# A change to a kernel

A Trainium2 kernel in raw Bass. Each change is traced through the code before it is run; then its result is given, and at the end why.

## The inputs

The reference program's inputs, by name, type and shape:

~~~text
L0_attn_x: float32 [4, 1024, 128]
L0_attn_in_proj_w: float32 [512, 128]
L0_attn_A_log: float32 [256, 16]
L0_attn_B_mat: float32 [256, 16]
L0_attn_C_mat: float32 [256, 16]
L0_attn_out_proj_w: float32 [128, 256]
L0_attn_ln_w: float32 [128]
L0_attn_ln_b: float32 [128]
L0_ffn_gate_w: float32 [128, 8]
L0_ffn_gate_b: float32 [8]
L0_ffn_w1: float32 [8, 128, 256]
L0_ffn_b1: float32 [8, 256]
L0_ffn_w2: float32 [8, 256, 128]
L0_ffn_b2: float32 [8, 128]
L1_attn_Wq: float32 [8, 128, 128]
L1_attn_Wk: float32 [8, 128, 128]
L1_attn_Wv: float32 [8, 128, 128]
L1_ffn_router_w: float32 [64, 128]
L1_ffn_correction_bias: float32 [64]
L1_ffn_up_w: float32 [64, 128, 64]
L1_ffn_down_w: float32 [64, 64, 128]
L1_ffn_shared_up_w: float32 [128, 256]
L1_ffn_shared_down_w: float32 [256, 128]
L2_attn_in_proj_w: float32 [512, 128]
L2_attn_conv_w: float32 [256, 1, 4]
L2_attn_conv_b: float32 [256]
L2_attn_x_proj_w: float32 [33, 256]
L2_attn_A_log: float32 [16]
L2_attn_D: float32 [256]
L2_attn_out_proj_w: float32 [128, 256]
L2_ffn_router_w: float32 [8, 128]
L2_ffn_W1: float32 [8, 128, 512]
L2_ffn_b1: float32 [8, 512]
L2_ffn_W2: float32 [8, 512, 128]
L2_ffn_b2: float32 [8, 128]
L3_attn_W_qkvb: float32 [3088, 128]
L3_attn_W_o: float32 [128, 1024]
L3_attn_ln_g: float32 [128]
L3_attn_ln_b: float32 [128]
L3_ffn_gate_w: float32 [128, 8]
L3_ffn_experts: float32 [8, 128, 128]
~~~

## The kernel

This version passes the check below. Parts that the changes do not touch are left out, as marked.

~~~python
import concourse.bass as bass
from concourse import mybir
from contextlib import ExitStack
F32 = mybir.dt.float32
BF16 = mybir.dt.bfloat16
U32 = mybir.dt.uint32
ALU = mybir.AluOpType
ACT = mybir.ActivationFunctionType
AX = mybir.AxisListType
P = 128
BATCH, SEQ, C = 4, 1024, 128
T = BATCH * SEQ
NT = T // P
# ... lines 14 to 19 left out
class Chain:
    def __init__(self, eng, sem, base=0):
        self.eng, self.sem, self.base, self.n = eng, sem, base, 0
    def link(self, ins):
        self.n += 1
        ins.then_inc(self.sem, 1)
        self.eng.wait_ge(self.sem, self.base + self.n)
def bcast(ap, n):
    return ap.unsqueeze(len(ap.shape)).to_broadcast(list(ap.shape) + [n])
class Stage:
    def __init__(self, nc, name):
        self.nc, self.name, self.ctx, self.sems = nc, name, ExitStack(), []
    def __enter__(self):
        return self
    def __exit__(self, *a):
        self.ctx.close()
        self.nc.clear_and_free_semaphores(self.sems)
        self.nc.all_engine_barrier()
    def sb(self, name, shape, dt=F32):
        return self.ctx.enter_context(self.nc.sbuf_tensor(f"{self.name}_{name}", shape, dt))
    def ps(self, name, shape=(P, 512), dt=F32):
        return self.ctx.enter_context(self.nc.psum_tensor(f"{self.name}_{name}", list(shape), dt))
    def sem(self, name):
        self.sems.append(self.nc.alloc_semaphore(f"{self.name}_{name}"))
        return self.sems[-1]
class Norm:
    def __init__(self, nc, s, X, XN, XT, ident, banks):
        self.nc, self.X, self.XN, self.XT, self.ident, self.banks = nc, X, XN, XT, ident, banks
# ... lines 48 to 100 left out
def mixer_and_top2(nc, X, XN, XT, ident, x_dram, in_proj_w, A_log, B_mat, C_mat, out_proj_w, ln_w, ln_b, gate_w, gate_b, w1, b1, w2, b2):
    DI, DS = B_mat.shape
# ... lines 103 to 107 left out
    HT = H // P
    NH = E * HT
# ... lines 110 to 130 left out
    with Stage(nc, "mix") as s:
# ... lines 132 to 143 left out
        S, G = (s.sb(n, [P, NSEG, SEQ]) for n in ("S", "G"))
# ... lines 145 to 164 left out
        lg, ex, rank, tmp = (s.sb(n, [P, TPB, E]) for n in ("lg", "ex", "rank", "tmp"))
# ... lines 166 to 171 left out
        pj, po, ph = ([s.ps(f"{n}{k}") for k in range(2)] for n in ("pj", "po", "ph"))
        acc, tr = s.ps("acc"), s.ps("tr")
        w_in, c_in, w_mm, w_copied, exp_ready, pj_mm, pj_used, scanned, y_ready = (s.sem(n) for n in (
            "w_in", "c_in", "w_mm", "w_copied", "exp_ready", "pj_mm", "pj_used", "scanned", "y_ready"))
        reach_ready, most_ready, out_mm, x_added, ch, fix, apart = (s.sem(n) for n in (
            "reach_ready", "most_ready", "out_mm", "x_added", "vector_chain", "fix", "apart"))
# ... lines 178 to 187 left out
        with nc.Block() as block:
# ... lines 189 to 488 left out
            def _(dve):
                c = Chain(dve, ch)
                tt, ts, stt, redu = nc.vector.tensor_tensor, nc.vector.tensor_scalar, nc.vector.scalar_tensor_tensor, nc.vector.tensor_reduce
                def correct(b, k, d):
# ... lines 493 to 496 left out
                    L = limS[:].rearrange("p k d -> p (k d)")[:, bass.ds(n, 1)]
# ... lines 498 to 688 left out
            def _(sp):
                for dst, src in ((wq, Wq), (wk, Wk), (wv, Wv)):
                    sp.dma_start(dst[:], src.rearrange("h e d -> e h d")).then_inc(w_in, 16)
# ... lines 692 to 820 left out
def moe_grouped(nc, X, XN, XT, ident, router_w, bias, up_w, down_w, shared_up, shared_down):
    E, I = router_w.shape[0], up_w.shape[2]
    G, TOPG, K = 8, 4, 8
# ... lines 824 to 836 left out
    with Stage(nc, "grp") as s:
# ... lines 838 to 846 left out
        m1, m2, cnt, rank, tmp = (s.sb(n, [P, TPG, G]) for n in ("m1", "m2", "cnt", "rank", "tmp"))
# ... lines 848 to 855 left out
        ph, lx, po, tr = ([s.ps(f"{n}{k}") for k in range(2)] for n in ("ph", "lx", "po", "tr"))
# ... lines 857 to 859 left out
        up_mm, relu_done, sq_done, h_done, down_mm, o_copied, tr_mm, x_added, ch = (s.sem(n) for n in (
# ... lines 861 to 864 left out
        with nc.Block() as block:
# ... lines 866 to 889 left out
            def _(pool):
                nc.gpsimd.memset(reset[:], 1.0).then_inc(made, 1)
                pool.wait_ge(made, 1)
                nc.gpsimd.memset(reset[:, :, 0:1], 0.0).then_inc(made, 1)
# ... lines 894 to 998 left out
            def _(dve):
# ... lines 1000 to 1003 left out
                def flat(a):
                    return a[:].rearrange("p t g -> p (t g)")
# ... lines 1006 to 1093 left out
def selective_scan(nc, X, XN, XT, ident, in_proj_w, conv_w, conv_b, x_proj_w, A_log, D, out_proj_w):
    DI, TAPS = conv_w.shape[0], conv_w.shape[2]
    CT = DI // P
    N = A_log.shape[0]
    PAD = TAPS - 1
    L = 64
# ... lines 1100 to 1103 left out
    ROW = 1 + 2 * N
    with Stage(nc, "ssm") as s:
# ... lines 1106 to 1118 left out
        after = s.sb("after", [P, P])
# ... lines 1120 to 1150 left out
        G = s.sb("G", [P, 2, GROUP])
# ... lines 1152 to 1156 left out
        acc = s.ps("acc")
# ... lines 1158 to 1167 left out
        E_ready, EB_ready, bc_mm, G_ready, sum_mm, Mt_ready, y_mm, y_ready, out_mm, x_added, ch, ach = (s.sem(n) for n in (
# ... lines 1169 to 1173 left out
        with nc.Block() as block:
            @block.sync
            def _(sp):
                sp.dma_start(wi[:], in_proj_w.rearrange("(k p) c -> p k c", p=P)).then_inc(w_in, 16)
                sp.dma_start(wx[:], x_proj_w).then_inc(w_in, 16)
                sp.dma_start(wo[:], out_proj_w).then_inc(w_in, 16)
                sp.dma_start(cw[:], conv_w.rearrange("(k p) a t -> p k (a t)", p=P)).then_inc(c_in, 16)
                sp.dma_start(cbias[:], conv_b.rearrange("(k p) -> p k", p=P)).then_inc(c_in, 16)
                sp.dma_start(Ds[:], D.rearrange("(k p) -> p k", p=P)).then_inc(c_in, 16)
                sp.dma_start(negA[:], A_log.rearrange("(a n) -> a n", a=1).to_broadcast([P, N])).then_inc(c_in, 16)
                for k in range(P // N):
                    sp.dma_start(negArow[k * N:(k + 1) * N], A_log.rearrange("(n a) -> n a", a=1)).then_inc(c_in, 16)
            @block.gpsimd
            def _(pool):
# ... lines 1188 to 1211 left out
                for part in range(3):
                    pool.wait_ge(made, 19 + 4 * part)
                    for h in range(HALF):
                        base = -(h * 4 * N + part * N)
                        nc.gpsimd.affine_select(out=selC[:, :, h * L:(h + 1) * L], in_=selC[:, :, h * L:(h + 1) * L], compare_op=ALU.not_equal, fill=1.0,
                                                base=base, pattern=[[-1, N], [0, L]], channel_multiplier=1).then_inc(made, 1)
                        nc.gpsimd.affine_select(out=selR[:, h], in_=selR[:, h], compare_op=ALU.not_equal, fill=1.0,
                                                base=base, pattern=[[0, P // N], [-1, N]], channel_multiplier=1).then_inc(made, 1)
# ... lines 1220 to 1242 left out
            def _(pe):
# ... lines 1244 to 1246 left out
                for k in range(CT):
                    nc.tensor.transpose(pj[1][:, k * P:(k + 1) * P], wo[:, k * P:(k + 1) * P], ident[:])
                    last = nc.tensor.transpose(sm[:, k * P:k * P + ROW], wx[:, k * P:(k + 1) * P], ident[0:ROW, 0:ROW])
# ... lines 1250 to 1255 left out
                def project(b):
                    for n in range(8):
# ... lines 1258 to 1263 left out
                        at = b * SEQ + half * GROUP
# ... lines 1265 to 1468 left out
            def _(dve):
# ... lines 1470 to 1552 left out
                def back(b):
                    par = b % 2
                    for k in range(CT):
                        for g in range(2):
                            m = b * 4 + k * 2 + g
                            at = slice(g * GROUP, (g + 1) * GROUP)
# ... lines 1559 to 1563 left out
                    for half in range(2):
                        t0 = b * TPB + half * TPG
# ... lines 1566 to 1578 left out
def capacity_route(nc, X, XN, XT, ident, router_w, idx, rows, capacity, prefetch):
    E = router_w.shape[0]
    with Stage(nc, "route") as s:
        rw = s.sb("rw", [E, C])
        rwT = s.sb("rwT", [P, E])
        lg, ex, rank, tmp, hot = (s.sb(n, [P, NT, E]) for n in ("lg", "ex", "rank", "tmp", "hot"))
        hot16 = s.sb("hot16", [P, NT, E], BF16)
        red, prob, keep = (s.sb(n, [P, NT, 1]) for n in ("red", "prob", "keep"))
        pb = s.sb("pb", [P, T])
        before = s.sb("before", [P, P])
# ... lines 1589 to 1607 left out
        ahead_ready, cnt_mm, cnt_ready, cntT_mm, ch = (s.sem(n) for n in (
# ... lines 1609 to 1611 left out
        with nc.Block() as block:
            @block.sync
            def _(sp):
                sp.dma_start(rw[:], router_w).then_inc(rw_in, 16)
                prefetch(sp)
            @block.gpsimd
            def _(pool):
                nc.gpsimd.memset(steep[:], 100.0).then_inc(steep_made, 1)
                nc.gpsimd.memset(before[:], LEAST).then_inc(made, 1)
                nc.gpsimd.iota(number[:], pattern=[[P, NT]], base=(E - 1) * capacity, channel_multiplier=1).then_inc(made, 1)
                for e in range(E):
                    nc.gpsimd.memset(first[:, e:e + 1], float((e - 1) * capacity)).then_inc(made, 1)
                pool.wait_ge(made, 2 + E)
                nc.gpsimd.affine_select(out=before[:], in_=before[:], compare_op=ALU.is_gt, fill=0.0, base=0,
                                        pattern=[[1, P]], channel_multiplier=-1).then_inc(made, 1)
# ... lines 1627 to 1696 left out
            def _(dve):
# ... lines 1698 to 1703 left out
                tt(lg[:], lg[:], red[:].to_broadcast([P, NT, E]), ALU.subtract).then_inc(shifted, 1)
                dve.wait_ge(exp_ready, 1)
                c.link(redu(red[:], ex[:], AX.X, ALU.add))
                nc.vector.reciprocal(prob[:], red[:]).then_inc(prob_ready, 1)
# ... lines 1708 to 1715 left out
                for i in range(NT):
                    a, b, p_i, to = i * P, (i + 1) * P, prob[:, i], ahead_of(i)
                    if i in ON_ACT:
                        wait_free(dve, i, ON_ACT)
                        stt(to[:, a:b], pb[:, a:b], p_i, before[:], ALU.subtract, ALU.is_lt).then_inc(diag_ready, 1)
# ... lines 1721 to 1726 left out
                    stt(to[:, a:b], pb[:, a:b], p_i, before[:], ALU.subtract, ALU.is_lt).then_inc(ahead_ready, 1)
# ... lines 1728 to 1741 left out
def moe_capacity(nc, X, XN, XT, ident, router_w, W1, b1, W2, b2):
    E, F = W1.shape[0], W1.shape[2]
    KT = F // P
    CAP = -(-T * 5 // (E * 4))
    TPE = CAP // P
    ROWS = (E - 1) * CAP
# ... lines 1748 to 1750 left out
    UNITS = [(0, g * TPG, TPG) for g in range(NG)]
# ... lines 1752 to 1754 left out
    with Stage(nc, "cap") as s:
# ... lines 1756 to 1764 left out
        def prefetch(sp):
            sp.dma_start(w1[:], W1.rearrange("e c f -> c e f")).then_inc(w_in, 16)
# ... lines 1767 to 1770 left out
            sp.dma_start(xs_dram[0:ROWS].rearrange("(a p) c -> p a c", p=P), zero[:]).then_inc(cleared, 16)
        with nc.Block() as block:
            @block.gpsimd
            def _(pool):
                nc.gpsimd.memset(zero[:], 0.0).then_inc(zeroed, 1)
                nc.gpsimd.iota(unused[:], pattern=[[P, (E - 1) * TPE]], base=T, channel_multiplier=1).then_inc(zeroed, 1)
                pool.wait_ge(zeroed, 2)
                nc.gpsimd.tensor_copy(zero[:, :, C], unused[:]).then_inc(zeroed, 1)
        capacity_route(nc, X, XN, XT, ident, router_w, idx, rows, CAP, prefetch)
        with Stage(nc, "experts") as s1:
# ... lines 1781 to 1794 left out
            def wait_stored(eng, U):
                if U < ND:
                    eng.wait_ge(stored[U % 4], 16 * (U // 4 + 1))
                else:
                    eng.wait_ge(put[U % 4], 16 * sum(n for V, (e, a, n) in enumerate(UNITS[:U + 1]) if V >= ND and V % 4 == U % 4))
            with nc.Block() as block:
                @block.gpsimd
                def _(pool):
                    pool.wait_ge(cleared, 16)
                    for i in range(NT):
                        nc.gpsimd.indirect_dma_start(xs_dram, bass.IndirectOffsetOnAxis(ap=idx[:, i:i + 1], axis=0), rows[:, i], None).then_inc(sent, 16)
                    pool.wait_ge(sent, 16 * NT)
                    for U in range(ND - 4, ND):
                        wait_stored(pool, U)
                    for U in range(ND, NU):
                        e, a, n = UNITS[U]
                        pool.wait_ge(place_ready, e)
                        pool.wait_ge(yo_ready, U + 1)
                        for t in range(n):
                            nc.gpsimd.indirect_dma_start(y_dram, bass.IndirectOffsetOnAxis(ap=place[:, e - 1, a + t:a + t + 1], axis=0),
                                                         yo[:, U % 4, t], None).then_inc(put[U % 4], 16)
                @block.sync
                def _(sp):
# ... lines 1818 to 1822 left out
                    def store(U):
                        e, a, n = UNITS[U]
                        r0 = a * P
                        sp.wait_ge(yo_ready, U + 1)
                        sp.dma_start(y_dram[r0:r0 + n * P].rearrange("(a p) c -> p a c", p=P), yo[:, U % 4, 0:n]).then_inc(stored[U % 4], 16)
# ... lines 1828 to 1837 left out
                    for g in range(NG):
                        r0 = g * GROUP
                        sp.dma_start(XN[:, g * TPG:(g + 1) * TPG], y_dram[r0:r0 + GROUP].rearrange("(a p) c -> p a c", p=P)).then_inc(back_in[g], 16)
# ... lines 1841 to 1892 left out
                def _(act):
                    act.wait_ge(w_in, 64)
                    for U, (e, a, n) in enumerate(UNITS):
                        for k in range(KT):
                            act.wait_ge(up_mm, U * KT + k + 1)
                            if k == 0 and U >= 2:
                                act.wait_ge(dn_mm, U - 1)
                            nc.scalar.activation(h[:, U % 2, k, 0:n * P], up[k % 2][:, 0:n * P], ACT.Relu,
                                                 bias=b1s[:, e * KT + k:e * KT + k + 1]).then_inc(relu_done, 1)
                        act.wait_ge(dn_mm, U + 1)
                        if U >= 2:
                            act.wait_ge(bk_mm, U - 1)
                        nc.scalar.activation(yT[:, U % 2, 0:n * P], dn[U % 2][:, 0:n * P], ACT.Identity, bias=b2s[:, e:e + 1]).then_inc(yT_ready, 1)
# ... lines 1906 to 1934 left out
def delta_rule(nc, X, XN, XT, ident, W_qkvb, W_o, ln_g, ln_b):
    S = BATCH
    D_ = 64
    NH = W_o.shape[1] // D_
    F = 2 * D_
    XP = D_ + 2
    JT = SEQ // P
    HQ = 4
    HD = NH * D_
    EPS = 1e-5
    SCALE = 1.0 / D_ ** 0.5
    UNIT_ROW = (0, 8, 13, 7)
    GROUPS, where = [], {}
    for s_ in range(S):
# ... lines 1949 to 1955 left out
    NORM = 16
    ROWS = NORM + 2 * S
    with Stage(nc, "delta") as s:
        wE = s.sb("wE", [P, 2, NH, XP])
        wv = s.sb("wv", [P, HD])
        wbT = s.sb("wbT", [P, NH])
        dots = s.sb("dots", [P, ROWS, JT, NH])
        h_dram = nc.dram_tensor("delta_h", [P, NT, C], F32).ap()
        h_out, h_in = s.sem("h_out"), s.sem("h_in")
        woT = s.sb("woT", [P, HD // P, C])
        with Stage(nc, "wload") as s1:
# ... lines 1967 to 1976 left out
            with nc.Block() as block:
                @block.sync
                def _(sp):
                    for part in range(3):
                        for h2 in range(2):
                            src = rows[:, part * D_:(part + 1) * D_, :].rearrange("(a g) o m -> g o a m", g=2)[h2]
                            sp.dma_start(wn[h2 * D_:(h2 + 1) * D_, part], src).then_inc(w_in, 16)
                    sp.dma_start(wbn[:], rows[:, 3 * D_, :]).then_inc(w_in, 16)
                    sp.dma_start(wo_n[:], W_o).then_inc(w_in, 16)
                    sp.dma_start(offset[:], ln_b.rearrange("(a c) -> a c", a=1).to_broadcast([P, C])).then_inc(offset_in, 16)
                    sp.wait_ge(norm.xn_ready, NT)
                    sp.dma_start(h_dram, XN[:]).then_inc(h_out, 16)
                @block.tensor
                def _(pe):
                    pe.wait_ge(w_in, 128)
                    for part in range(3):
                        for a in range(NCH):
                            last = nc.tensor.transpose(pw[part * 2 + a // 4][:, (a % 4) * P:(a % 4 + 1) * P], wn[:, part, a], ident[:])
                    nc.tensor.transpose(pw[6][:, 0:NH], wbn[:], ident[0:NH, 0:NH]).then_inc(w_mm, 1)
                    for a in range(NCH):
                        if a == 4:
                            pe.wait_ge(w_copied, 7)
                        last = nc.tensor.transpose(pw[7 if a < 4 else 0][:, (a % 4) * P:(a % 4 + 1) * P], wo_n[:, a * P:(a + 1) * P], ident[:])
                        if a % 4 == 3:
                            last.then_inc(w_mm, 1)
                    for g in range(NG):
                        norm.turn(pe, g)
                @block.scalar
                def _(act):
# ... lines 2006 to 2016 left out
                    nc.scalar.activation(wbT[:], pw[6][:, 0:NH], ACT.Copy).then_inc(w_copied, 1)
# ... lines 2018 to 2024 left out
                def _(dve):
                    norm.vector(dve)
                @block.gpsimd
                def _(pool):
                    pool.wait_ge(offset_in, 16)
                    for g in range(NG):
                        pool.wait_ge(norm.xn_ready, (g + 1) * TPG)
                        x = X[:, g * TPG:(g + 1) * TPG]
                        nc.gpsimd.tensor_tensor(x, x, offset[:].unsqueeze(1).to_broadcast([P, TPG, C]), ALU.add).then_inc(x_moved, 1)
                    pool.wait_ge(x_moved, NG)
        XTj = XT[:].rearrange("p (t j n) -> p t j n", t=S, j=JT)
        with Stage(nc, "dots") as s1:
# ... lines 2037 to 2043 left out
            UNITS = [(hq, rows) for hq in range(2) for rows in (FOLDED, SUMMED)]
            NU = len(UNITS)
            PB = 3
            ON_VECTOR = (3, 2)
# ... lines 2048 to 2059 left out
            def product(I, u, p):
                hq, rows = UNITS[u]
                s_, r0, i0, n = rows[p]
                hs = slice(hq * HQ, (hq + 1) * HQ)
                a0 = 2 * s_ + 1 + i0
                key = g[:, I % 2, 2 * s_:2 * s_ + 1, hs].to_broadcast([P, n, HQ, F])
# ... lines 2066 to 2075 left out
            with nc.Block() as block:
                @block.gpsimd
                def _(pool):
                    pool.wait_ge(h_out, 16)
                    for I in range(NI):
                        for u, p in PARTS:
                            s_, r0, i0, n = UNITS[u][1][p]
                            pool.wait_ge(g_ready, NF * I + 2 * s_ + 1 + i0 + n)
                            if p == 0:
                                wait_slot(pool, I, u)
                            dst, a, key = product(I, u, p)
                            nc.gpsimd.tensor_tensor(dst, a, key, ALU.mult).then_inc(pp_ready, 1)
# ... lines 2088 to 2122 left out
                def _(act):
# ... lines 2124 to 2131 left out
                    def clip(I, u, p):
                        wait_product(act, I, u, p)
                        s_, r0, i0, n = UNITS[u][1][p]
                        v_ = slot[(I * NU + u) % SLOTS][:, r0 + i0:r0 + i0 + n].rearrange("p n h f -> p (n h f)")
                        nc.scalar.activation(v_, v_, ACT.Relu).then_inc(relu_done, 1)
                    def sums(I, u, p):
# ... lines 2138 to 2142 left out
                        s_, r0, i0, n = rows[p]
                        for r in range(r0 + i0, r0 + i0 + n):
                            for h in range(HQ):
                                h0 = hh * HH + hq * HQ + h
                                v_ = slot[(I * NU + u) % SLOTS][:, r, h]
                                ins = nc.scalar.activation(v_, v_, ACT.Relu, accum_out=dots[:, 8 + r, j, h0:h0 + 1])
                        if p == 2:
                            ins.then_inc(summed, 1)
                    def keep_key(I):
                        hq, rows = UNITS[ON_VECTOR[0]]
                        s_ = rows[ON_VECTOR[1]][0]
                        act.wait_ge(g_ready, NF * I + 2 * s_ + 1)
                        if I:
                            act.wait_ge(vp_ready, I)
                        nc.scalar.activation(key_p[:].rearrange("p (h f) -> p h f", h=HQ), g[:, I % 2, 2 * s_, hq * HQ:(hq + 1) * HQ], ACT.Copy).then_inc(key_ready, 1)
# ... lines 2158 to 2184 left out
                def _(dve):
# ... lines 2186 to 2203 left out
                    def norms(I):
# ... lines 2205 to 2208 left out
                        redu(dots[:, NORM:NORM + NF, j, hh * HH:(hh + 1) * HH], g[:, I % 2], AX.X, ALU.add, apply_absolute_value=True).then_inc(n_ready, 1)
                    def collect(I, u):
# ... lines 2211 to 2216 left out
                        redu(dots[:, 0:8, j, h0:h0 + HQ], fold[:].rearrange("p (n h f) -> p n h f", h=HQ, f=FW),
# ... lines 2218 to 2221 left out
                    for I in range(NI):
# ... lines 2223 to 2229 left out
                        dst, a, key = product(I, *ON_VECTOR)
                        dve.wait_ge(key_ready, I + 1)
                        tt(dst, a, key_p[:].rearrange("p (a h f) -> p a h f", a=1, h=HQ).to_broadcast(list(a.shape)), ALU.mult).then_inc(vp_ready, 1)
                        norms(I + 1)
                    collect(NI - 1, 2)
# ... lines 2235 to 2330 stand in the diff
            lT = s1.sb("lT", [P, 2, HD // P, P])
            pv = [s1.ps(f"pv{k}") for k in range(2)]
            pt = [[s1.ps(f"pt{k}{h}") for h in range(2)] for k in range(2)]
            po, tr = s1.ps("po"), s1.ps("tr")
# ... lines 2335 to 2338 left out
            eps = s1.sb("eps", [P, 1])
            affine_in, consts, diag_ready, ach, turned, xnT_ready, y_mm, y_taken, xt_ready, fch = (s1.sem(n) for n in (
                "affine_in", "consts", "diag_ready", "act_chain", "turned", "xnT_ready", "y_mm", "y_taken", "xt_ready", "factor_chain"))
            std_ready, factors_ready, normed = ([s1.sem(f"{n}{k}") for k in range(2)] for n in ("std_ready", "factors_ready", "normed"))
            NN = JT * S
            LAST = NN + 9
            STATS, NORM, TURN, GAIN, NORM_2, TURN_2 = 4, 7, 8, 9, 11, 12
            def due(n, at):
                j, k = divmod(n - at, S)
                return j if k == 0 and 0 <= j < JT else None
            v_mm, v_ready, acc_first, part_ready, added, acc_ready, t_mm, lT_ready, out_mm, x_done = (s1.sem(n) for n in (
                "v_mm", "v_ready", "acc_first", "part_ready", "added", "acc_ready", "t_mm", "lT_ready", "out_mm", "x_done"))
            NPART = S * (S - 1) // 2
            with nc.Block() as block:
                @block.tensor
                def _(pe):
# ... lines 2355 to 2362 left out
                    def sums(j, t):
# ... lines 2364 to 2367 left out
                        for a in range(HD // P):
                            ins = nc.tensor.transpose(pt[t % 2][a // 4][:, (a % 4) * P:(a % 4 + 1) * P],
                                                      acc[:, n % 2].rearrange("p h d -> p (h d)")[:, a * P:(a + 1) * P], ident[:])
                        ins.then_inc(t_mm, 1)
                    def project(n):
# ... lines 2373 to 2378 left out
                        for a in range(HD // P):
                            nc.tensor.matmul(po[:, 0:C], lT[:, n % 2, a], woT[:, a], start=(a == 0), stop=False)
                        nc.tensor.matmul(po[:, 0:C], ident[:], XN[:, t * JT + j], start=False, stop=True).then_inc(out_mm, 1)
# ... lines 2382 to 2385 left out
                    def late(n):
                        j = due(n, TURN_2)
# ... lines 2388 to 2391 left out
                        j = due(n, TURN)
# ... lines 2393 to 2396 left out
                        j = due(n, GAIN)
                        if j is not None:
                            pe.wait_ge(xnT_ready, j + 1)
                            for t in range(S):
                                y = tr[:, t * P:(t + 1) * P]
# ... lines 2402 to 2407 stand in the diff
                    pe.wait_ge(diag_ready, 1)
                    for j in range(JT):
                        for t in range(S):
# ... lines 2411 to 2418 left out
                def _(act):
# ... lines 2420 to 2427 left out
                    def finish(n):
# ... lines 2429 to 2432 left out
                        nc.scalar.activation(XN[:, t * JT + j], po[:, 0:C], ACT.Copy, accum_out=total[:, 0, t:t + 1]).then_inc(x_done, 1)
                    def statistics(j, second, src):
                        c.link(nc.scalar.activation(negm[:, second], total[:, second], ACT.Copy, scale=-1.0 / C))
                        for t in range(S):
                            ins = nc.scalar.activation(square[:, t], src[:, t * JT + j], ACT.Square, bias=negm[:, second, t:t + 1],
                                                       accum_out=spread[:, second, t:t + 1])
                        c.link(ins)
                        nc.scalar.activation(dev[:, second], spread[:, second], ACT.Sqrt, bias=eps[:], scale=1.0 / C).then_inc(std_ready[second], 1)
                    def normalise(j, second, src):
                        act.wait_ge(factors_ready[second], j + 1)
                        for t in range(S):
                            ins = nc.scalar.activation(XN[:, t * JT + j], src[:, t * JT + j], ACT.Identity,
                                                       bias=move[:, second, t:t + 1], scale=rstd[:, second, t:t + 1])
                        ins.then_inc(normed[second], 1)
                    def late(n):
                        j = due(n, NORM_2)
                        if j is not None:
                            normalise(j, 1, X)
                        j = due(n, TURN_2)
                        if j is not None:
                            act.wait_ge(turned, 2 * j + 2)
                            nc.scalar.activation(XTj[:, :, j], tr[:].rearrange("p (t n) -> p t n", t=S), ACT.Copy).then_inc(xt_ready, 1)
                        j = due(n, STATS)
                        if j is not None:
                            act.wait_ge(x_done, S * (j + 1))
                            statistics(j, 0, XN)
                        j = due(n, NORM)
                        if j is not None:
                            normalise(j, 0, XN)
                        j = due(n, TURN)
                        if j is not None:
                            act.wait_ge(turned, 2 * j + 1)
                            nc.scalar.activation(xnT[:], tr[:], ACT.Copy).then_inc(xnT_ready, 1)
                        j = due(n, GAIN)
                        if j is not None:
                            act.wait_ge(y_mm, j + 1)
                            for t in range(S):
                                ins = nc.scalar.activation(X[:, t * JT + j], tr[:, t * P:(t + 1) * P], ACT.Copy, accum_out=total[:, 1, t:t + 1])
                            ins.then_inc(y_taken, 1)
# ... lines 2472 to 2477 stand in the diff
                    for j in range(JT):
                        for t in range(S):
                            n = j * S + t
# ... lines 2481 to 2489 left out
                    for n in range(NN, LAST + S):
                        finish(n - 1)
                        late(n)
# ... lines 2493 to 2498 stand in the diff
                    nc.gpsimd.memset(eps[:], LN_EPS).then_inc(consts, 1)
                @block.vector
                def _(dve):
                    tt = nc.vector.tensor_tensor
                    def factors(n):
                        for second, at in enumerate((NORM, NORM_2)):
                            j = due(n, at)
                            if j is not None:
# ... lines 2507 to 2512 stand in the diff
                    for j in range(JT):
                        for t in range(S):
                            n = j * S + t
# ... lines 2516 to 2518 left out
                            ins = tt(acc[:, n % 2], v[:, j % 2, 0], bcast(alpha[:, t, 0, j], D_), ALU.mult)
# ... lines 2520 to 2522 left out
                            for r in range(1, t + 1):
                                tt(part[:, r - 1], v[:, j % 2, r], bcast(alpha[:, t, r, j], D_), ALU.mult).then_inc(part_ready, 1)
                            for r in range(1, t + 1):
# ... lines 2526 to 2531 left out
                                ins = tt(acc[:, n % 2], acc[:, n % 2], part[:, r - 1], ALU.add)
# ... lines 2533 to 2536 left out
def sinkhorn_places(nc, XT, ident, gate_w, v, chosen, place, order_b, number, experts, w, w_in):
# ... lines 2538 to 2541 left out
    ROWS = BATCH * E
    EIGHT = 8
    with Stage(nc, "sink") as s:
# ... lines 2545 to 2551 left out
        left = s.sb("left", [ROWS, 2, SEQ])
        best = s.sb("best", [ROWS, TAKEN])
        spot = s.sb("spot", [ROWS, TAKEN], U32)
        spot_f = s.sb("spot_f", [ROWS, TAKEN])
        vt = [s.ps(f"vt{h}") for h in range(2)]
        lg, sums_, ct = s.ps("logits"), s.ps("sums"), s.ps("chosenT")
        gw_in, made, logits_mm, own_ready, sums_mm, vt_mm, left_ready, spot_ready, chosen_mm = (s.sem(n) for n in (
            "gw_in", "made", "logits_mm", "own_ready", "sums_mm", "vt_mm", "left_ready", "spot_ready", "chosen_mm"))
        best_ready, vp_ready, chosen_ready, ch = (s.sem(n) for n in ("best_ready", "vp_ready", "chosen_ready", "vector_chain"))
        with nc.Block() as block:
            @block.sync
            def _(sp):
                sp.dma_start(gw[:], gate_w).then_inc(gw_in, 16)
                sp.dma_start(w[:], experts.rearrange("e c f -> c e f")).then_inc(w_in, 16)
            @block.gpsimd
            def _(pool):
                nc.gpsimd.memset(ones[:], 1.0).then_inc(made, 1)
                for e in range(E):
                    nc.gpsimd.memset(number[:, e:e + 1], e + 1.0).then_inc(made, 1)
            @block.tensor
            def _(pe):
                pe.wait_ge(gw_in, 16)
                for i in range(NT):
                    last = nc.tensor.matmul(lg[:, i * E:(i + 1) * E], XT[:, i * P:(i + 1) * P], gw[:], start=True, stop=True)
                last.then_inc(logits_mm, 1)
                pe.wait_ge(made, 1)
                for it in range(ITERS):
                    pe.wait_ge(own_ready, it + 1)
                    nc.tensor.matmul(sums_[:, 0:ROWS], ones[:], own_sum[:].rearrange("p b e -> p (b e)"), start=True, stop=True).then_inc(sums_mm, 1)
                pe.wait_ge(vp_ready, 1)
                for t in range(TPB):
                    ins = nc.tensor.transpose(vt[t // TPG][0:ROWS, (t % TPG) * P:(t % TPG + 1) * P], vp[:, t].rearrange("p b e -> p (b e)"), ident[:])
# ... lines 2584 to 2586 left out
                nc.tensor.transpose(ct[:, 0:ROWS], spot_f[:], ident[0:ROWS, 0:ROWS]).then_inc(chosen_mm, 1)
            @block.scalar
            def _(act):
                for h in range(2):
                    act.wait_ge(vt_mm, h + 1)
                    nc.scalar.activation(left[:, 0, h * GROUP:(h + 1) * GROUP], vt[h][0:ROWS, :], ACT.Copy).then_inc(left_ready, 1)
            @block.vector
            def _(dve):
                c = Chain(dve, ch)
                tt, ts, redu = nc.vector.tensor_tensor, nc.vector.tensor_scalar, nc.vector.tensor_reduce
                dve.wait_ge(made, 1 + E)
                c.link(nc.vector.tensor_tensor_scan(place[:], ones[:, 0:1].to_broadcast([P, SEQ]), ones[:, 0:1].to_broadcast([P, SEQ]),
# ... lines 2599 to 2626 left out
                nc.vector.tensor_copy(chosen[:], ct[:, 0:ROWS]).then_inc(chosen_ready, 1)
                dve.wait_ge(chosen_ready, 1)
def sinkhorn_experts(nc, X, XN, XT, ident, out_dram, gate_w, experts):
    E = experts.shape[0]
    EPB = GROUP // C
    SETS = 3
    TPB = SEQ // P
    ROWS = BATCH * E
# ... lines 2635 to 2637 left out
    with Stage(nc, "exp") as s:
# ... lines 2639 to 2649 left out
        key, taken = (s.sb(n, [P, NT, E]) for n in ("key", "taken"))
        rowm = s.sb("rowm", [P, NT, 1])
        rk = s.ps("rank")
        po = [[s.ps(f"po{k}{h}") for h in range(E // EPB)] for k in range(SETS)]
        out_mm, vec_added, part_ready, pool_added, ch, fold, x_out, hit_ready, rank_mm, coef_ready = (s.sem(n) for n in (
            "out_mm", "vec_added", "part_ready", "pool_added", "vector_chain", "fold", "x_out", "hit_ready", "rank_mm", "coef_ready"))
        with nc.Block() as block:
            @block.sync
            def _(sp):
                for g in range(NG):
                    sp.wait_ge(vec_added, (g + 1) * TPG // 2)
                    sp.wait_ge(pool_added, (g + 1) * TPG // 2)
                    sp.dma_start(out_dram[:, g * TPG:(g + 1) * TPG], X[:, g * TPG:(g + 1) * TPG]).then_inc(x_out, 16)
                sp.wait_ge(x_out, 16 * NG)
# ... lines 2664 to 2696 left out
            def _(act):
                for k in range(NT // 2):
                    i = 2 * k + 1
                    act.wait_ge(coef_ready, i // TPB + 1)
                    act.wait_ge(out_mm, i + 1)
                    if k >= 2:
                        act.wait_ge(pool_added, k - 1)
                    for e in range(E):
                        ins = nc.scalar.activation(part[:, k % 2, e * C:(e + 1) * C], po[i % SETS][e // EPB][:, (e % EPB) * C:(e % EPB + 1) * C],
                                                   ACT.Identity, scale=coef[:, i, e:e + 1])
                    ins.then_inc(part_ready, 1)
            @block.gpsimd
            def _(pool):
                c = Chain(pool, fold)
                for k in range(NT // 2):
                    i = 2 * k + 1
                    pool.wait_ge(part_ready, k + 1)
                    w_ = E * C // 2
                    while w_ >= C:
                        c.link(nc.gpsimd.tensor_tensor(part[:, k % 2, 0:w_], part[:, k % 2, 0:w_], part[:, k % 2, w_:2 * w_], ALU.add))
                        w_ //= 2
                    nc.gpsimd.tensor_tensor(X[:, i], X[:, i], part[:, k % 2, 0:C], ALU.add).then_inc(pool_added, 1)
            @block.vector
            def _(dve):
# ... lines 2721 to 2727 left out
                def coefficients(b):
# ... lines 2729 to 2737 left out
                    tt(coef[:, own], key[:, own], v[:, own], ALU.mult).then_inc(coef_ready, 1)
# ... lines 2739 to 2757 left out
def program(nc, in_, out):
    s = Stage(nc, "all")
    with s:
        X = s.sb("x", [P, NT, C])
        XN = s.sb("xn", [P, NT, C])
        XT = s.sb("xt", [P, T])
# ... lines 2764 to 2769 left out
            def _(pool):
                nc.gpsimd.memset(ident[:], 0.0).then_inc(made, 1)
                pool.wait_ge(made, 1)
                nc.gpsimd.affine_select(out=ident[:], in_=ident[:], compare_op=ALU.not_equal, fill=1.0, base=0,
                                        pattern=[[-1, P]], channel_multiplier=1).then_inc(made, 1)
                pool.wait_ge(made, 2)
# ... lines 2776 to 2805 left out
~~~

## The check

Each version is built for the chip and then run in the instruction-level simulator with its race detector on. The run must end, and the outputs must be finite and agree with the reference within bounds. A version can fail by a data race, a semaphore race, a deadlock, NaN or inf, wrong values, a read of memory that it has not written, or a refusal by the build. The simulator fills memory that was never written with NaN and refuses most reads of bytes that still belong to an earlier tile. The race detector takes semaphore waits and drains, with what follows from them, as order. Queue order serves between TensorE's matmuls and transposes, except in the row-tile case below; on another engine it does not order a compute instruction's write after an earlier compute instruction's read, whatever the distance. It also counts as data races, when nothing orders them, two engines on one PSUM bank and 32-partition quadrant, reads included; two matmuls from different row tiles of one tiling mode into one bank and quadrant; and two Pool instructions in which different Q7 cores both read or both write the same 16 partitions, the cores being counted from each operand's start partition. A wait on an engine's compute instruction covers its earlier compute instructions. Most reads of SBUF or PSUM bytes last written under another tensor's name are refused, padding included.

## Change 1, to the kernel above

~~~diff
--- before.py
+++ after.py
@@ -2235,96 +2235,12 @@
                     dve.wait_ge(d_ready, 2 * NI)
                     dve.wait_ge(n_ready, NI)
         alpha = s.sb("alpha", [P, S, S, JT, NH])
-        with Stage(nc, "alg") as s1:
+        with Stage(nc, "out") as s1:
             W1 = JT * NH
-            beta = s1.sb("beta", [P, S, W1])
-            kd = s1.sb("kd", [P, S, W1])
-            den = s1.sb("den", [P, S, W1])
+            beta, kd, den = (s1.sb(n, [P, S, W1]) for n in ("beta", "kd", "den"))
             m = s1.sb("m", [P, S, S, W1])
-            tmp = s1.sb("tmp", [P, W1])
-            acc = s1.sb("acc", [P, W1])
-            pb = s1.ps("pb")
-            b_mm, b_ready, ch = s1.sem("b_mm"), s1.sem("b_ready"), s1.sem("vector_chain")
-            with nc.Block() as block:
-                @block.sync
-                def _(sp):
-                    sp.dma_start(XN[:], h_dram).then_inc(h_in, 16)
-                @block.tensor
-                def _(pe):
-                    for i in range(NT):
-                        last = nc.tensor.matmul(pb[:, i * NH:(i + 1) * NH], XT[:, i * P:(i + 1) * P], wbT[:], start=True, stop=True)
-                    last.then_inc(b_mm, 1)
-                @block.scalar
-                def _(act):
-                    act.wait_ge(b_mm, 1)
-                    nc.scalar.activation(beta[:].rearrange("p t w -> p (t w)"), pb[:], ACT.Sigmoid).then_inc(b_ready, 1)
-                @block.vector
-                def _(dve):
-                    c = Chain(dve, ch)
-                    tt, ts = nc.vector.tensor_tensor, nc.vector.tensor_scalar
-                    dve.wait_ge(b_ready, 1)
-                    c.link(nc.vector.memset(alpha[:], 0.0))
-                    def d(*key):
-                        return dots[:, where[key]].rearrange("p j h -> p (j h)")
-                    def mul(out, a, b):
-                        c.link(tt(out, a, b, ALU.mult))
-                    def add(out, a, b):
-                        c.link(tt(out, a, b, ALU.add))
-                    rows_ = dots[:, NORM:ROWS].rearrange("p t j h -> p (t j h)")
-                    c.link(nc.vector.reciprocal(rows_, rows_))
-                    def flat(rows_):
-                        return rows_.rearrange("p t j h -> p t (j h)")
-                    def scale_groups(of_queries, of_keys, keys):
-                        for step in range(2):
-                            for t0, n, s_, isq, r0 in GROUPS:
-                                rows_ = flat(dots[:, r0:r0 + 2 * n - 1:2])
-                                by = (of_queries if isq else of_keys)[:, t0:t0 + n] if step == 0 else keys[:, s_:s_ + 1].to_broadcast([P, n, W1])
-                                ins = tt(rows_, rows_, by, ALU.mult)
-                                ins.then_inc(ch, 1)
-                            c.n += len(GROUPS)
-                            dve.wait_ge(ch, c.base + c.n)
-                    nk = flat(dots[:, NORM:ROWS:2])
-                    nq = flat(dots[:, NORM + 1:ROWS:2])
-                    scale_groups(nq, nk, nk)
-                    c.link(nc.vector.memset(kd[:, 0], 1.0))
-                    for t in range(1, S):
-                        if t == 1:
-                            c.link(nc.vector.tensor_copy(kd[:, 1], d("k", 1, 0)))
-                        else:
-                            add(kd[:, t], d("k", t, 0), d("k", t, 1))
-                            if t == 3:
-                                add(kd[:, t], kd[:, t], d("k", t, 2))
-                    for t in range(S):
-                        if t == 0:
-                            c.link(nc.vector.tensor_copy(den[:, 0], d("q", 0, 0)))
-                        else:
-                            add(den[:, t], d("q", t, 0), d("q", t, 1))
-                            for s_ in range(2, t + 1):
-                                add(den[:, t], den[:, t], d("q", t, s_))
-                    mul(beta[:], beta[:], kd[:])
-                    c.link(ts(kd[:], kd[:], EPS, None, ALU.add))
-                    c.link(nc.vector.reciprocal(kd[:], kd[:]))
-                    c.link(ts(den[:], den[:], EPS, None, ALU.add))
-                    c.link(nc.vector.reciprocal(den[:], den[:]))
-                    c.link(ts(den[:], den[:], SCALE, None, ALU.mult))
-                    scale_groups(den, kd, kd)
-                    for t in range(S):
-                        c.link(nc.vector.tensor_copy(m[:, t, t], beta[:, t]))
-                        for r in range(t):
-                            mul(acc[:], d("k", t, r), m[:, r, r])
-                            for s_ in range(r + 1, t):
-                                mul(tmp[:], d("k", t, s_), m[:, s_, r])
-                                add(acc[:], acc[:], tmp[:])
-                            mul(acc[:], acc[:], beta[:, t])
-                            c.link(ts(m[:, t, r], acc[:], -1.0, None, ALU.mult))
-                    for t in range(S):
-                        for r in range(t + 1):
-                            a = alpha[:, t, r].rearrange("p j h -> p (j h)")
-                            mul(a, d("q", t, r), m[:, r, r])
-                            for s_ in range(r + 1, t + 1):
-                                mul(tmp[:], d("q", t, s_), m[:, s_, r])
-                                add(a, a, tmp[:])
-        with Stage(nc, "out") as s1:
+            tmp, low = s1.sb("tmp", [P, W1]), s1.sb("low", [P, W1])
+            b_mm, b_ready, ch = s1.sem("b_mm"), s1.sem("b_ready"), s1.sem("algebra_chain")
             v = s1.sb("v", [P, 2, S, NH, D_])
             acc = s1.sb("acc", [P, 2, NH, D_])
             part = s1.sb("part", [P, S - 1, NH, D_])
@@ -2402,6 +2318,9 @@
                                 nc.tensor.matmul(y, xnT[:, t * P:(t + 1) * P], diag[:], start=True, stop=False)
                                 ins = nc.tensor.matmul(y, ident[:], X[:, t * JT + j], start=False, stop=True)
                             ins.then_inc(y_mm, 1)
+                    for i in range(NT):
+                        last = nc.tensor.matmul(po[:, i * NH:(i + 1) * NH], XT[:, i * P:(i + 1) * P], wbT[:], start=True, stop=True)
+                    last.then_inc(b_mm, 1)
                     for t in range(S):
                         values(0, t)
                     pe.wait_ge(h_in, 16)
@@ -2472,6 +2391,8 @@
                             act.wait_ge(y_taken, j + 1)
                             statistics(j, 1, X)
                     c = Chain(act, ach)
+                    act.wait_ge(b_mm, 1)
+                    nc.scalar.activation(beta[:].rearrange("p t w -> p (t w)"), po[:], ACT.Sigmoid).then_inc(b_ready, 1)
                     act.wait_ge(consts, 1)
                     for t in range(S):
                         take(0, t)
@@ -2493,6 +2414,7 @@
                     act.wait_ge(xt_ready, JT)
                 @block.sync
                 def _(sp):
+                    sp.dma_start(XN[:], h_dram).then_inc(h_in, 16)
                     sp.dma_start(gain[:], ln_g.rearrange("(c a) -> c a", a=1)).then_inc(affine_in, 16)
                 @block.gpsimd
                 def _(pool):
@@ -2507,6 +2429,71 @@
                                 dve.wait_ge(std_ready[second], j + 1)
                                 c.link(nc.vector.reciprocal(rstd[:, second], dev[:, second]))
                                 tt(move[:, second], negm[:, second], rstd[:, second], ALU.mult).then_inc(factors_ready[second], 1)
+                    def algebra():
+                        c = Chain(dve, ch)
+                        ts = nc.vector.tensor_scalar
+                        def d(*key):
+                            return dots[:, where[key]].rearrange("p j h -> p (j h)")
+                        def mul(out, a, b):
+                            c.link(tt(out, a, b, ALU.mult))
+                        def add(out, a, b):
+                            c.link(tt(out, a, b, ALU.add))
+                        rows_ = dots[:, NORM:ROWS].rearrange("p t j h -> p (t j h)")
+                        c.link(nc.vector.reciprocal(rows_, rows_))
+                        def flat(rows_):
+                            return rows_.rearrange("p t j h -> p t (j h)")
+                        def scale_groups(of_queries, of_keys, keys):
+                            for step in range(2):
+                                for t0, n, s_, isq, r0 in GROUPS:
+                                    rows_ = flat(dots[:, r0:r0 + 2 * n - 1:2])
+                                    by = (of_queries if isq else of_keys)[:, t0:t0 + n] if step == 0 else keys[:, s_:s_ + 1].to_broadcast([P, n, W1])
+                                    ins = tt(rows_, rows_, by, ALU.mult)
+                                    ins.then_inc(ch, 1)
+                                c.n += len(GROUPS)
+                                dve.wait_ge(ch, c.base + c.n)
+                        nk = flat(dots[:, NORM:ROWS:2])
+                        nq = flat(dots[:, NORM + 1:ROWS:2])
+                        scale_groups(nq, nk, nk)
+                        c.link(nc.vector.memset(kd[:, 0], 1.0))
+                        for t in range(1, S):
+                            if t == 1:
+                                c.link(nc.vector.tensor_copy(kd[:, 1], d("k", 1, 0)))
+                            else:
+                                add(kd[:, t], d("k", t, 0), d("k", t, 1))
+                                if t == 3:
+                                    add(kd[:, t], kd[:, t], d("k", t, 2))
+                        for t in range(S):
+                            if t == 0:
+                                c.link(nc.vector.tensor_copy(den[:, 0], d("q", 0, 0)))
+                            else:
+                                add(den[:, t], d("q", t, 0), d("q", t, 1))
+                                for s_ in range(2, t + 1):
+                                    add(den[:, t], den[:, t], d("q", t, s_))
+                        dve.wait_ge(b_ready, 1)
+                        mul(beta[:], beta[:], kd[:])
+                        c.link(ts(kd[:], kd[:], EPS, None, ALU.add))
+                        c.link(nc.vector.reciprocal(kd[:], kd[:]))
+                        c.link(ts(den[:], den[:], EPS, None, ALU.add))
+                        c.link(nc.vector.reciprocal(den[:], den[:]))
+                        c.link(ts(den[:], den[:], SCALE, None, ALU.mult))
+                        scale_groups(den, kd, kd)
+                        for t in range(S):
+                            c.link(nc.vector.tensor_copy(m[:, t, t], beta[:, t]))
+                            for r in range(t):
+                                mul(low[:], d("k", t, r), m[:, r, r])
+                                for s_ in range(r + 1, t):
+                                    mul(tmp[:], d("k", t, s_), m[:, s_, r])
+                                    add(low[:], low[:], tmp[:])
+                                mul(low[:], low[:], beta[:, t])
+                                c.link(ts(m[:, t, r], low[:], -1.0, None, ALU.mult))
+                        for t in range(S):
+                            for r in range(t + 1):
+                                a = alpha[:, t, r].rearrange("p j h -> p (j h)")
+                                mul(a, d("q", t, r), m[:, r, r])
+                                for s_ in range(r + 1, t + 1):
+                                    mul(tmp[:], d("q", t, s_), m[:, s_, r])
+                                    add(a, a, tmp[:])
+                    algebra()
                     c = Chain(dve, fch)
                     dve.wait_ge(affine_in, 16)
                     nc.vector.tensor_scalar(diag[:], ident[:], gain[:], None, ALU.mult).then_inc(diag_ready, 1)
~~~

### Trace

1. The diff, hunk by hunk.
 - Hunk 1: the "alg" stage and its block go. `beta, kd, den, m, tmp` move into "out" (`s1`), `acc` [P, W1] becomes `low`, PSUM `pb` goes, and `b_mm, b_ready, ch` are made in "out". `memset(alpha[:], 0.0)` goes.
 - Hunk 2: PE issues NT matmuls into `po`, then `b_mm`.
 - Hunk 3: ACT waits `b_mm`, writes `beta` from `po`, incs `b_ready`.
 - Hunk 4: SP issues `dma_start(XN[:], h_dram)` in "out", inc `h_in`.
 - Hunk 5: DVE gets `algebra()`, called before `c = Chain(dve, fch)`; the `b_ready` wait moves to just before `mul(beta...)`.

2. Sizes. `pt[t % 2][a // 4]` with two banks per k allows HD // P up to 8. The old `pb[:]` of 512 columns was copied whole into `beta` [P, S, W1], and S * W1 = 4 * 8 * NH = 512 gives NH = 16, so W1 = 128 and HD = 1024. The new sigmoid maps `po[:]`, default shape (P, 512), onto 512 values of `beta`. Matmul i writes columns 16i..16i+15; i = 0 gives 0..15, i = 16 gives 256..271, i = 31 gives 496..511. Every column is written before the read, and i = t * 8 + j matches beta's (t, j, h) order.

3. Space. In PSUM, "out" holds `pv` 2, `pt` 4, `po`, `tr`: 8 banks of 2 KiB, and `pb` adds none now. In SBUF the moved tensors are 3 * 2048 + 8192 + 2 * 512 = 15360 bytes per partition. Printed "out" tensors: `v` 32 KiB, `acc` 8, `part` 12, `lT` 8, plus a few KiB. Outer: X, XN, XT 48 KiB, `wE` 8.25, `wv` 4, `dots` 12, `woT` 4, `alpha` 8. The printed total is near 165 KiB against about 208 usable per the Trainium skill on SBUF. Some outer allocations are left out, but tens of KiB remain.

4. `alpha` without its memset: is an unwritten element read? The algebra writes `alpha[:, t, r]` for r in 0..t: t = 0 writes (0,0), t = 2 writes (2,0..2), t = 3 writes (3,0..3). The DVE reads are `bcast(alpha[:, t, 0, j], D_)` and `bcast(alpha[:, t, r, j], D_)` for r in 1..t. With t = 0 only (0,0) is read; t = 3 reads (3,0..3). The upper triangle has no printed reader. `mul(a, ...)` writes before `add(a, a, tmp)` reads.

5. `m`, `kd`, `den`, `low`, `tmp` under their new names. `kd[:, 0]` is memset, `kd[:, 1]` copied, 2 and 3 added; `den[:, 0..3]` is written before the EPS add. `m[:, t, t]` is copied at the top of trip t. For t = 3, r = 0: `low` = d("k",3,0) * m[0,0], then s_ = 1 and 2 read m[1,0] and m[2,0], written in trips 1 and 2. For t = 3, r = 2 the inner range is empty. `low` and `tmp` are always written by a mul before an add. `wbT` and `dots` belong to stage "delta" and were filled in earlier stages, each ended by `all_engine_barrier`.

6. Same-engine hazards in `algebra`. Each result goes through `c.link`, whose `wait_ge(ch, base + n)` follows the increment. In `scale_groups` the groups are issued without waits between, then `c.n += len(GROUPS)` and one wait; step 1 starts after all of step 0. `ch` has only DVE incrementing it. The final `add` or `mul` into alpha is linked, so the later `tt(acc...)` reads completed data. Python scope: `c` inside `algebra` is local, while `factors` sees the outer `c`, bound to `fch` after the call and before any call of `factors`. `tt` is bound at the head of the function.

7. `beta`: ACT writes it after `act.wait_ge(b_mm, 1)`; DVE first touches it at `mul(beta[:], beta[:], kd[:])`, directly after `dve.wait_ge(b_ready, 1)`. Earlier algebra lines read only `dots` and write `kd`, `den`. ACT does not write `beta` again.

8. `po` reused: can PE's `project(0)` overwrite or collide with ACT's sigmoid read? The last b matmul incs `b_mm`; PE completes matmuls in program order (the Trainium skill's TensorE page), so ACT's read follows all 32. Next PE writes go to `pv` in `values(0, t)`. The next write of `po` is `matmul(po[:, 0:C], lT[:, n % 2, a], woT[:, a], start=(a == 0)...)`. Its `lT` comes from `pt`, the transposes of `acc`, which DVE forms from `alpha`, which depends on the passed `b_ready` wait. The exact waits at the head of `sums` and `project` are left out, but data flow through `acc` and `lT` needs them in the version that passes, with DVE's b_ready wait ahead. The read is ordered before the write.
 Accumulation bits: each b matmul is single, start=True, and none accumulates; project starts with start=True for a = 0, clearing the bank's bits.

9. XN and h_in. The DMA into XN now starts in "out". Among its readers and writers: `matmul(po, ident, XN[...])` after `pe.wait_ge(h_in, 16)`; ACT's `finish` writes XN after `out_mm`; `statistics` and `normalise` later. The first ACT write follows PE's matmul, which follows the wait. The older read of XN by the store is closed by `pool.wait_ge(h_out, 16)` in "dots" and the barrier. `h_in` lives in "delta" and has one increment of 16.

10. XT. The b matmuls read all of XT. ACT's `XTj[:, :, j]` write occurs in `late` at TURN_2, far after ACT's own `b_mm` wait on that queue. Ordered.

11. Deadlock. PE: b matmuls wait on nothing printed, then values. ACT: `b_mm`, sigmoid, `consts` (Pool memset, independent), `take(0, t)`. DVE: algebra needs only `b_ready`, then `affine_in` from SP, then `diag_ready`. PE waits `h_in` and `diag_ready`, both supplied without any PE step past the b matmuls and values. If values(0, 2) waits for a take to free `pv`, ACT reaches that take after the sigmoid, which PE has already fed. No cycle.

12. Removed barriers. The "alg" exit ordered alpha, beta and pb; of those, alpha is DVE to DVE, beta has `b_ready`, and po is closed in step 8. XN has `h_in`, as before. Operand legality: a PSUM read by ACT, SBUF operands for DVE, a DMA DRAM to SBUF; all are kinds the memories allow.

13. Forecast: no fault was found. The riskiest new access is the b projection in `po`, shared with `project`; it is closed by `dve.wait_ge(b_ready, 1)` ahead of alpha, acc and lT. The remaining doubt lies in the left-out waits and any left-out reader of alpha's upper triangle. A pass is expected.

Verdict before the run: it passes the check (chance of passing: 90 in 100).

### Result

The version produced NaN or inf.

~~~text
NonfiniteError: delta_dots has 1 nonfinite elements, 0.002034505208333333%
~~~

## Trying a fix

The message reports one nonfinite element in `delta_dots`. Its percentage makes that 1 in 49152, or 128 * 3 * 128: likely a three-row `scale_groups` operand. `algebra()` reads `NORM` when it is called. The outer `NORM = 16` marks the norm rows, but "out" rebinds the name in `STATS, NORM, TURN, ... = 4, 7, 8, ...` before the call. Moving the algebra below that line makes the reciprocal cover rows 7 to 23, inverting dot products too; a zero there likely gives inf. `nk` and `nq` then start at rows 7 and 8 instead of 16 and 17. A repair must give the algebra the value 16 while the schedule keeps 7. Saving it under another name before the rebinding does both, whatever the left-out lines use.

~~~diff
--- before.py
+++ after.py
@@ -2238,4 +2238,5 @@
         with Stage(nc, "out") as s1:
             W1 = JT * NH
+            NORM_ROW = NORM
             beta, kd, den = (s1.sb(n, [P, S, W1]) for n in ("beta", "kd", "den"))
             m = s1.sb("m", [P, S, S, W1])
@@ -2439,5 +2440,5 @@
                         def add(out, a, b):
                             c.link(tt(out, a, b, ALU.add))
-                        rows_ = dots[:, NORM:ROWS].rearrange("p t j h -> p (t j h)")
+                        rows_ = dots[:, NORM_ROW:ROWS].rearrange("p t j h -> p (t j h)")
                         c.link(nc.vector.reciprocal(rows_, rows_))
                         def flat(rows_):
@@ -2452,6 +2453,6 @@
                                 c.n += len(GROUPS)
                                 dve.wait_ge(ch, c.base + c.n)
-                        nk = flat(dots[:, NORM:ROWS:2])
-                        nq = flat(dots[:, NORM + 1:ROWS:2])
+                        nk = flat(dots[:, NORM_ROW:ROWS:2])
+                        nq = flat(dots[:, NORM_ROW + 1:ROWS:2])
                         scale_groups(nq, nk, nk)
                         c.link(nc.vector.memset(kd[:, 0], 1.0))
~~~

With `NORM_ROW` at 16 the reciprocal again covers only the eight norm rows, and `nk` and `nq` have four rows each, as in the passing kernel. The schedule still sees 7. No memory, instruction or semaphore is added. The algebra now reads `dots` before the `b_ready` wait, but the `all_engine_barrier` at the end of "dots" orders the earlier ScalarE sums; the remaining risk lies in the left-out lines. A pass is the likelier result. Chance of passing: 87 in 100.

The patched version passed the check.

The pass confirms that the rebound `NORM` was the only fault that the check sees; the patched version was not run on a chip. The patch cures it and gives up no part of the change. Renaming the schedule's `NORM` would also mend it. The three-row operand and the zero dot product were guesses that no run tested. The ScalarE sums were ordered before the algebra by the `all_engine_barrier` at the end of "dots".

## Why change 1 failed

The rule is Python scoping, read from the code: a `with` block opens no scope, and a nested function looks up an enclosing local when it is called, not where its text stands. In the passing kernel the stage "alg" ran before the schedule's assignment in "out", so the same text saw the row index. A chip would receive the same wrong access patterns and compute wrong results (not run).

The trace in hindsight. Step 6 checked Python scope only for `c`, `factors` and `tt`, though `algebra` also takes `NORM` and `ROWS` from the enclosing function. Step 5 accepted that `dots` had been filled earlier and never worked out which rows `dots[:, NORM:ROWS]` selects at the new call. It assumed that a moved text keeps its meaning; both assignments to `NORM` are printed, and evaluating the slice would have shown the change.

Step 13's "no fault was found" falls with it. The b projection in `po`, which it ranked as riskiest, is unchanged in the patched version, which passed. The sizes in steps 2 and 3 recount correctly. Step 7 says too much in "read only `dots`": the lines before `mul(beta[:], beta[:], kd[:])` also read `kd` and `den` and write `dots`. None of them touches `beta`, so its conclusion on `beta` holds.

To carry over. When a block of a Python-built kernel moves past other statements of the same function, look up every free name it uses, constants included, and evaluate its slices with the value bound at the new call.
